# Attention phase, GpSimd prologue: order of the first-step rotary work and the layer-norm powers, with the wait between them

A Trainium2 kernel in raw Bass, reviewed for correctness before it was run.

## The reference

~~~python
import numpy as np
import jax
import jax.numpy as jnp
def _softmax(x, axis=-1):
    return jax.nn.softmax(x, axis=axis)
def _gelu(x):
    return jax.nn.gelu(x, approximate=True)
def _silu(x):
    return jax.nn.silu(x)
def _sigmoid(x):
    return jax.nn.sigmoid(x)
def _layernorm(x, axis=-1, eps=1e-05):
    m = jnp.mean(x, axis=axis, keepdims=True)
    v = jnp.var(x, axis=axis, keepdims=True)
    return (x - m) / jnp.sqrt(v + eps)
def _scatter_add(tgt, idx, src, axis=0):
    return tgt.at[idx].add(src)
def _segment_sum(src, seg, n):
    return jax.ops.segment_sum(src, seg, n)
kernel_name = 'mk_macaron_d1_jaxref_r8_adf06d'
def setup_inputs(seed: int=0):
    np.random.seed(seed)
    _w = jnp.asarray
    def _L0_attn_setup():
        import jax, jax.numpy as jnp
        import numpy as np
        HIDDEN = 256
        NUM_HEADS = 16
        NUM_KV_HEADS = 4
        HEAD_DIM = 128
        ROPE_BASE = 10000.0
        def apply_rope(x):
            B, H, S, D = x.shape
            half = D // 2
            inv_freq = 1.0 / ROPE_BASE ** (jnp.arange(half, dtype=jnp.float32) / half)
            ang = jnp.arange(S, dtype=jnp.float32)[:, None] * inv_freq[None, :]
            cos = jnp.cos(ang).astype(x.dtype)
            sin = jnp.sin(ang).astype(x.dtype)
            x1, x2 = (x[..., :half], x[..., half:])
            return jnp.concatenate([x1 * cos - x2 * sin, x1 * sin + x2 * cos], axis=-1)
        key = jax.random.key(seed)
        ks = jax.random.split(key, 6)
        B, S = (2, 256)
        sd = 1.0 / np.sqrt(HIDDEN)
        x = jax.random.normal(ks[0], (B, S, HIDDEN), dtype=jnp.float32)
        wq = jax.random.normal(ks[1], (NUM_HEADS * HEAD_DIM, HIDDEN), dtype=jnp.float32) * sd
        wk = jax.random.normal(ks[2], (NUM_KV_HEADS * HEAD_DIM, HIDDEN), dtype=jnp.float32) * sd
        wv = jax.random.normal(ks[3], (NUM_KV_HEADS * HEAD_DIM, HIDDEN), dtype=jnp.float32) * sd
        wo = jax.random.normal(ks[4], (HIDDEN, NUM_HEADS * HEAD_DIM), dtype=jnp.float32) * sd
        key_weights = jnp.ones((NUM_HEADS,), dtype=jnp.float32)
        return {'x': x, 'wq': wq, 'wk': wk, 'wv': wv, 'wo': wo, 'key_weights': key_weights}
    _L0_attn_in = _L0_attn_setup()
    def _L0_ffn_setup():
        import jax, jax.numpy as jnp
        import numpy as np
        TOP_K = 2
        EPS = 1e-06
        key = jax.random.key(seed)
        ks = jax.random.split(key, 5)
        B, S, D, E = (4, 256, 256, 8)
        sd = 1.0 / np.sqrt(D)
        return {'x': jax.random.normal(ks[0], (B, S, D), jnp.float32), 'router_w': jax.random.normal(ks[1], (D, E), jnp.float32) * sd, 'router_b': jnp.zeros((E,), jnp.float32), 'expert_w': jax.random.normal(ks[2], (E, D, D), jnp.float32) * sd, 'expert_b': jnp.zeros((E, D), jnp.float32), 'proj_w': jax.random.normal(ks[3], (D, D), jnp.float32) * sd, 'proj_b': jnp.zeros((D,), jnp.float32), 'norm_w': jnp.ones((D,), jnp.float32)}
    _L0_ffn_in = _L0_ffn_setup()
    _d = {'L0_attn_x': _L0_attn_in['x'], 'L0_attn_wq': _L0_attn_in['wq'], 'L0_attn_wk': _L0_attn_in['wk'], 'L0_attn_wv': _L0_attn_in['wv'], 'L0_attn_wo': _L0_attn_in['wo'], 'L0_attn_key_weights': _L0_attn_in['key_weights'], 'L0_ffn_router_w': _L0_ffn_in['router_w'], 'L0_ffn_router_b': _L0_ffn_in['router_b'], 'L0_ffn_expert_w': _L0_ffn_in['expert_w'], 'L0_ffn_expert_b': _L0_ffn_in['expert_b'], 'L0_ffn_proj_w': _L0_ffn_in['proj_w'], 'L0_ffn_proj_b': _L0_ffn_in['proj_b'], 'L0_ffn_norm_w': _L0_ffn_in['norm_w']}
    _x0 = _d['L0_attn_x']
    _d['L0_attn_x'] = jax.random.normal(jax.random.fold_in(jax.random.key(seed), 1), (4, 512, 256), dtype=_x0.dtype)
    del _x0
    return _d
def reference(L0_attn_x, L0_attn_wq, L0_attn_wk, L0_attn_wv, L0_attn_wo, L0_attn_key_weights, L0_ffn_router_w, L0_ffn_router_b, L0_ffn_expert_w, L0_ffn_expert_b, L0_ffn_proj_w, L0_ffn_proj_b, L0_ffn_norm_w):
    def _L0_attn_ref(x, wq, wk, wv, wo, key_weights):
        import jax, jax.numpy as jnp
        import numpy as np
        HIDDEN = 256
        NUM_HEADS = 16
        NUM_KV_HEADS = 4
        HEAD_DIM = 128
        ROPE_BASE = 10000.0
        def apply_rope(x):
            B, H, S, D = x.shape
            half = D // 2
            inv_freq = 1.0 / ROPE_BASE ** (jnp.arange(half, dtype=jnp.float32) / half)
            ang = jnp.arange(S, dtype=jnp.float32)[:, None] * inv_freq[None, :]
            cos = jnp.cos(ang).astype(x.dtype)
            sin = jnp.sin(ang).astype(x.dtype)
            x1, x2 = (x[..., :half], x[..., half:])
            return jnp.concatenate([x1 * cos - x2 * sin, x1 * sin + x2 * cos], axis=-1)
        B, S, _ = x.shape
        g = NUM_HEADS // NUM_KV_HEADS
        scale = HEAD_DIM ** (-0.5)
        q = (x @ wq.T).reshape(B, S, NUM_HEADS, HEAD_DIM).transpose(0, 2, 1, 3)
        k = (x @ wk.T).reshape(B, S, NUM_KV_HEADS, HEAD_DIM).transpose(0, 2, 1, 3)
        v = (x @ wv.T).reshape(B, S, NUM_KV_HEADS, HEAD_DIM).transpose(0, 2, 1, 3)
        q = apply_rope(q)
        k = apply_rope(k)
        k = jnp.repeat(k, g, axis=1)
        v = jnp.repeat(v, g, axis=1)
        k = k * key_weights[None, :, None, None]
        scores = jnp.einsum('bhqd,bhkd->bhqk', q, k) * scale
        causal = jnp.triu(jnp.ones((S, S), dtype=bool), k=1)
        scores = jnp.where(causal, -jnp.inf, scores)
        attn = jax.nn.softmax(scores, axis=-1)
        out = jnp.einsum('bhqk,bhkd->bhqd', attn, v)
        out = out.transpose(0, 2, 1, 3).reshape(B, S, NUM_HEADS * HEAD_DIM)
        return out @ wo.T
    def _L0_ffn_ref(x, router_w, router_b, expert_w, expert_b, proj_w, proj_b, norm_w):
        import jax, jax.numpy as jnp
        import numpy as np
        TOP_K = 2
        EPS = 1e-06
        B, S, D = x.shape
        E = router_b.shape[0]
        logits = jnp.einsum('bsd,de->bse', x, router_w) + router_b
        topk_vals, topk_idx = jax.lax.top_k(logits, TOP_K)
        topk_w = jax.nn.softmax(topk_vals, axis=-1)
        full_w = jnp.sum(jax.nn.one_hot(topk_idx, E, dtype=x.dtype) * topk_w[..., None], axis=-2)
        xf = x.reshape(-1, D)
        h = jnp.einsum('td,edf->etf', xf, expert_w) + expert_b[:, None, :]
        expert_out = jax.nn.silu(h)
        combined = jnp.einsum('etf,te->tf', expert_out, full_w.reshape(-1, E)).reshape(B, S, D)
        out = jnp.einsum('bsd,df->bsf', combined, proj_w) + proj_b
        y = x + out
        rms = jnp.sqrt(jnp.mean(y * y, axis=-1, keepdims=True) + EPS)
        return norm_w * (y / rms)
    x = L0_attn_x
    x = x + 0.5 * _L0_ffn_ref(_layernorm(x, axis=-1), L0_ffn_router_w, L0_ffn_router_b, L0_ffn_expert_w, L0_ffn_expert_b, L0_ffn_proj_w, L0_ffn_proj_b, L0_ffn_norm_w)
    x = x + _L0_attn_ref(_layernorm(x, axis=-1), L0_attn_wq, L0_attn_wk, L0_attn_wv, L0_attn_wo, L0_attn_key_weights)
    x = x + 0.5 * _L0_ffn_ref(_layernorm(x, axis=-1), L0_ffn_router_w, L0_ffn_router_b, L0_ffn_expert_w, L0_ffn_expert_b, L0_ffn_proj_w, L0_ffn_proj_b, L0_ffn_norm_w)
    return x
_drawn_inputs = setup_inputs
def setup_inputs(seed=0):
    import zlib
    import numpy as np
    out = dict(_drawn_inputs(seed))
    spreads = {'L0_attn_key_weights': (1.0, 0.2),
     'L0_ffn_router_b': (0.0, 0.1),
     'L0_ffn_expert_b': (0.0, 0.271),
     'L0_ffn_proj_b': (0.0, 0.1),
     'L0_ffn_norm_w': (1.0, 0.2)}
    factors = {}
    for name, (base, spread) in spreads.items():
        noise = np.random.default_rng([zlib.crc32(name.encode()), seed]).standard_normal(out[name].shape)
        drawn = base * np.exp(spread * noise) if base else spread * noise
        out[name] = jnp.asarray(drawn.astype(out[name].dtype))
    for name, factor in factors.items():
        out[name] = (out[name] * factor).astype(out[name].dtype)
    return out
~~~

## The kernel before

This version passed the check below.

Parts that the change does not touch are left out, as marked.

~~~python
from contextlib import ExitStack
import numpy as np
import concourse.bass as bass
from concourse import mybir
F32 = mybir.dt.float32
F32R = mybir.dt.float32r
U32 = mybir.dt.uint32
ALU = mybir.AluOpType
ACT = mybir.ActivationFunctionType
P = 128
D = 256
C = D // P
BATCH, SEQ = 4, 512
TOKENS = BATCH * SEQ
TILES = TOKENS // P
BT = SEQ // P
HEADS, KV, HD = 16, 4, 128
G = HEADS // KV
NR = G + 1
E = 8
LN_EPS = 1e-5
RMS_EPS = 1e-6
QKV = (G + 2) * HD
GW = C * QKV + G * D
COLS = C * E + C * D + E * C
ROWS = 2 * D + 2 * E + HEADS
BIG = 1e30
ROPE_BASE = 10000.0
# ... lines 29 to 34 left out
def ffn_phase(nc, tag, d, shared, step_sems, passed, first, split, out):
    x, ident, z, zh, zl, e_raw, wa_hi, wa_lo, cosT, sinT, ga, gb, gc, vT = shared
    raw_done, vt_done, wb_in, swap_in = step_sems
    with ExitStack() as ctx:
        def sb(name, shape, dt=F32):
            return ctx.enter_context(nc.sbuf_tensor(f"{tag}_{name}", shape, dt))
        def ps(name, shape):
            return ctx.enter_context(nc.psum_tensor(f"{tag}_{name}", shape, F32))
        def sem(name):
            return ctx.enter_context(nc.semaphore(f"{tag}_{name}"))
# ... lines 45 to 100 left out
        RING = len(ex_ps)
# ... lines 102 to 104 left out
        SUMS = (1, 2, 3, 5, 7)
        ACC = C * len(SUMS)
        PAIRS = C * 2
        GATE = 20
        LAST = BATCH - 1
# ... lines 110 to 170 left out
        def _(pool):
# ... lines 172 to 175 left out
            pool.tensor_tensor(warm[:, 1], warm[:, 0], mhalf[:], ALU.pow).then_inc(half_set, 1)
            def rstd(j):
                pool.wait_ge(ln_var, j - J0 + 1)
                pool.tensor_tensor(rs[:], ve[:], mhalf[:], ALU.pow).then_inc(rstd_done, 1)
# ... lines 180 to 198 left out
            def body(i, prev, more):
                if more or first:
                    rstd(i + 1)
                if prev:
                    inverse_rms(i - 1)
# ... lines 204 to 222 left out
            if first:
                rstd(0)
            pool.wait_ge(rows_in, 16)
            residual(0)
# ... lines 227 to 230 left out
            if first:
                rstd(BATCH + 1)
            for u in range(2):
                pool.wait_ge(rms, LAST + u + 1)
# ... lines 235 to 599 left out
                    expert(i, 0)
                    logits_back(i)
                    expert(i, 1)
                else:
                    expert(i, 0)
                    pe.wait_ge(r_split, 3)
                    router(i)
                    expert(i, 1)
                    logits_back(i)
                if prev:
                    expert(i, 2)
                weights_T(i)
                if prev:
                    project(i - 1)
                else:
                    pe.wait_ge(pick_done, 1)
                select(i, 0, prev)
                if not prev:
                    expert(i, 2)
                expert(i, 3)
                select(i, 1, prev)
                if more or first:
                    transpose_z(i + 1)
                select(i, 2, prev)
                expert(i, 4)
                select(i, 3, prev)
                expert(i, 5)
                select(i, 4, prev)
                expert(i, 6)
                select(i, 5, prev)
                select(i, 6, prev)
                expert(i, 7)
                select(i, 7, prev)
            if first:
                pe.wait_ge(ident_in, 16)
                transpose_z(0)
                pe.wait_ge(r_split, 3)
            body(0, False, True)
            pe.wait_ge(p_split, 1)
            with pe.Fori(1, LAST) as i:
                body(i, True, True)
            body(LAST, True, False)
            if first:
                pe.wait_ge(wa_in, 32)
                pe.wait_ge(zlo_done, C * (BATCH + 1))
                step_project(0)
                step_project(1)
            project(LAST)
            if first:
                transpose_z(BATCH + 1)
                pe.wait_ge(wb_in, 32)
                for k in range(2, NR + 1):
                    step_project(k)
def attention_phase(nc, d, shared, step_sems, passed, split):
    x, ident, z, zh, zl, _, wa_hi, wa_lo, cosT, sinT, ga, gb, gc, vT = shared
    raw_done, vt_done, wb_in, swap_in = step_sems
    wb, raw, swap = step_buffers(ga, gb, gc)
    with ExitStack() as ctx:
        def sb(name, shape, dt=F32):
            return ctx.enter_context(nc.sbuf_tensor(f"at_{name}", shape, dt))
        def ps(name, shape):
            return ctx.enter_context(nc.psum_tensor(f"at_{name}", shape, F32))
        def sem(name):
            return ctx.enter_context(nc.semaphore(f"at_{name}"))
        STEPS = KV * BATCH
        OFF = [P * (i * (i + 1) // 2) for i in range(BT)]
        TRI = OFF[-1] + BT * P
        QT = (3, 2, 0, 1)
        FILL = (((0, 0, 4 * P),), ((1, 0, 3 * P), (3, 3 * P, P)), ((2, 0, 2 * P),))
        NF = len(FILL)
        FCOL, FLEN = (0, SEQ, 2 * SEQ), (SEQ, SEQ, 2 * P)
        mask = sb("mask", [P, SEQ])
        st, mv, ve, rs = sb("st", [P, BT, 6]), sb("mv", [P, 3, BT, 2]), sb("ve", [P, 3, BT]), sb("rs", [P, 3, BT])
        mhalf, warm = sb("mhalf", [P, BT]), sb("warm", [P, BT])
        wa = (wa_hi, wa_lo)
        wo = [sb(f"wo{n}", [P, G, D], F32R) for n in range(2)]
        rot = [sb(f"rot{n}", [P, SEQ]) for n in range(2)]
        kh, kl = sb("kh", [P, 2, SEQ], F32R), sb("kl", [P, 2, SEQ], F32R)
        qh, ql = sb("qh", [P, G, SEQ], F32R), sb("ql", [P, G, SEQ], F32R)
        vh, vl = sb("vh", [P, BT, HD], F32R), sb("vl", [P, BT, HD], F32R)
        sm = [sb(f"sm{n}", [P, TRI]) for n in range(2)]
        pr = [sb(f"pr{n}", [P, TRI]) for n in range(2)]
        low, tot, inv = ([sb(f"{n}{k}", [P, BT]) for k in range(2)] for n in ("low", "tot", "inv"))
        pth = [sb(f"pth{n}", [P, TRI], F32R) for n in range(2)]
        ptl = [sb(f"ptl{n}", [P, TRI], F32R) for n in range(2)]
        oh, ol = sb("oh", [P, G, SEQ], F32R), sb("ol", [P, G, SEQ], F32R)
        pj = [ps(f"pj{n}", [P, SEQ]) for n in range(2)]
        sc = [ps(f"sc{n}", [P, SEQ]) for n in range(3)]
        pt = [ps(f"pt{n}", [P, SEQ]) for n in range(2)]
        o_ps = ps("o", [P, SEQ])
        PLACE = {3: (0, 0), 2: (1, 0), 0: (1, 3 * P), 1: (2, 0)}
        mask_in, wa_in, wo_in = (sem(n) for n in ("mask_in", "wa_in", "wo_in"))
        ln_stats, ln_aggr, ln_var, rstd_done, z_done = (sem(n) for n in ("ln_stats", "ln_aggr", "ln_var", "rstd_done", "z_done"))
        half_set = sem("half_set")
        tz_done, zhi_done, zlo_done = (sem(n) for n in ("tz_done", "zhi_done", "zlo_done"))
        pj_ready, sc_ready, pt_ready, o_ready = (sem(n) for n in ("pj_ready", "sc_ready", "pt_ready", "o_ready"))
        qh_done, vh_done, vl_done = (sem(n) for n in ("qh_done", "vh_done", "vl_done"))
        ex_done, hi_done, lo_done, oh_done, ol_done = (sem(n) for n in ("ex_done", "hi_done", "lo_done", "oh_done", "ol_done"))
        mx_done, inv_done, nm_done, xu_done = (sem(n) for n in ("mx_done", "inv_done", "nm_done", "xu_done"))
        sin_done, sum_done, ql_done, early = (sem(n) for n in ("sin_done", "sum_done", "ql_done", "early"))
        NORMS = ((0, BATCH - 2, pj), (1, BATCH - 1, pj), (2, 0, sc[:2]))
        EARLY = 3
        WA0 = 32
        LO0 = 2
        OL0 = 1
        K, Q0, V, Q1, VT, Q2, Q3 = range(7)
        BANK = {K: 0, Q0: 1, V: 0, Q1: 1, VT: 0, Q2: 1, Q3: 1}
        OUT_BANK = (1, 0)
        QFILL = (K, Q0, Q1, Q2, Q3)
        NEXT = (Q1, V, "W0", "W1", Q2, Q3, "K", "Q0", VT)
        BEFORE = 3
        FULL, BASE = len(NEXT), BEFORE + len(NEXT) - 2
        TAIL = BASE + FULL * (STEPS - 3)
        def proj_fill(t, k):
            if isinstance(t, int) and t == 0:
                return BEFORE
            if k in (K, Q0):
                if isinstance(t, int) and t < 3:
                    return 1 + k if t == 1 else BEFORE + 5 + k
                return BASE + FULL * (t - 3) + 7 + k
            if isinstance(t, int) and t == 1:
                return BEFORE + 1 + [Q1, V, Q2, Q3, None, None, VT].index(k)
            if isinstance(t, int) and t == STEPS - 1 and k == VT:
                return TAIL + FULL - 2
            return BASE + FULL * (t - 2) + 1 + NEXT.index(k)
        def out_fill(s, u):
            if isinstance(s, int) and s >= STEPS - 2:
                return TAIL + FULL - 2 + 2 * (s - (STEPS - 2)) + u + 1
            return BASE + FULL * s + 3 + u
        block = ctx.enter_context(nc.Block())
        @block.sync
        def _(sp):
            def load_proj(g, to, cols, done):
                for n in range(2):
                    src = split[bass.ds(g, 1), n, :, 0:C * QKV].rearrange("o p (c n) -> (o p) c n", c=C)
                    sp.dma_start(to[n][:, :, :].bitcast(F32), src[:, :, cols]).then_inc(done, 16)
            def load_wo(g):
                for n in range(2):
                    sp.dma_start(wo[n][:].rearrange("p h n -> p (h n)").bitcast(F32),
                                 split[bass.ds(g, 1), n, :, C * QKV:GW].rearrange("o p n -> (o p) n")).then_inc(wo_in, 16)
            FIRST, LATER = slice(0, 2 * HD), slice(2 * HD, QKV)
            def swaps(s, new_wo=None, new_proj=None):
                for r in range(NR):
                    sp.wait_ge(raw_done, NR * s + r + 1).then_inc(passed, 1)
                    sp.dma_start(swap[r][0:HD // 2, :], raw[r][HD // 2:HD, :]).then_inc(swap_in[r], 16)
                    sp.dma_start(swap[r][HD // 2:HD, :], raw[r][0:HD // 2, :]).then_inc(swap_in[r], 16)
                    if r == 1 and new_proj is not None:
                        load_proj(new_proj, wa, FIRST, wa_in)
                    if r == 3 and new_wo is not None:
                        load_wo(new_wo)
                    if r == NR - 1 and new_proj is not None:
                        load_proj(new_proj, wb, LATER, wb_in)
            sp.dma_start(mask[:], d["mask"]).then_inc(mask_in, 16)
            load_wo(0)
            with sp.Fori(1, BATCH - 1) as s:
                swaps(s)
            swaps(BATCH - 1, new_proj=1)
            with sp.Fori(1, KV - 1) as g:
                swaps(BATCH * g)
                swaps(BATCH * g + 1, new_wo=g)
                swaps(BATCH * g + 2)
                swaps(BATCH * g + 3, new_proj=g + 1)
            last = BATCH * (KV - 1)
            swaps(last)
            swaps(last + 1, new_wo=KV - 1)
            with sp.Fori(last + 2, STEPS) as s:
                swaps(s)
        @block.gpsimd
        def _(pool):
            def rest(s, r):
                pool.wait_ge(qh_done, NR * s + r + 1)
                to, lead = ((kl, kh) if r == 0 else (ql, qh))
                k = bass.ds(s % 2, 1) if r == 0 else slice(r - 1, r)
                pool.tensor_tensor(to[:, k, :], rot[r % 2][:].unsqueeze(1), lead[:, k, :].bitcast(F32),
                                   ALU.subtract).then_inc(ql_done, 1)
            def rotate(s, r):
                if r >= 2:
                    pool.wait_ge(ql_done, NR * s + r - 1)
                elif not (isinstance(s, int) and s == 0):
                    pool.wait_ge(ql_done, NR * s)
                pool.wait_ge(raw_done, NR * s + r + 1)
                pool.tensor_tensor(rot[r % 2][:], raw[r], cosT[:], ALU.mult)
                pool.wait_ge(swap_in[r], 32 * s + 32)
                pool.tensor_tensor(swap[r], swap[r], sinT[:], ALU.mult).then_inc(sin_done, 1)
                pool.wait_ge(sin_done, NR * s + r + 1)
                if isinstance(s, int) and s == 0 and r == EARLY:
                    pool.wait_ge(qh_done, EARLY)
                pool.tensor_tensor(rot[r % 2][:], rot[r % 2][:], swap[r], ALU.add).then_inc(sum_done, 1)
            def rstd(k):
                pool.wait_ge(ln_var, k + 1)
                pool.tensor_tensor(rs[:, k], ve[:, k], mhalf[:], ALU.pow).then_inc(rstd_done, 1)
            def rope(s):
                rotate(s, 0)
                for r in range(1, NR):
                    rest(s, r - 1)
                    rotate(s, r)
            pool.memset(mhalf[:], -0.5).then_inc(half_set, 1)
            pool.wait_ge(half_set, 1)
            pool.sem_inc(sin_done, EARLY)
            rotate(0, EARLY)
            rstd(0)
            rstd(1)
            for r in range(EARLY + 1, NR):
                rest(0, r - 1)
                rotate(0, r)
            with pool.Fori(1, STEPS) as s:
                rest(s - 1, NR - 1)
                rope(s)
            rest(STEPS - 1, NR - 1)
            rstd(2)
        @block.vector
        def _(dve):
            dve.sem_inc(wa_in, WA0)
            dve.sem_inc(lo_done, LO0)
            dve.sem_inc(ol_done, OL0)
            def norm_stats(k, b, banks):
                if k == 2:
                    dve.wait_ge(xu_done, 2 * (STEPS - BATCH + b + 1))
                for t in range(BT):
                    dve.bn_stats(st[:, t, :], x[:, b * BT + t, :]).then_inc(ln_stats, 1)
                dve.wait_ge(ln_stats, k * BT + BT)
                for t in range(BT):
                    dve.bn_aggr(mv[:, k, t, :], st[:, t, :]).then_inc(ln_aggr, 1)
                dve.wait_ge(ln_aggr, k * BT + BT)
                dve.tensor_scalar(ve[:, k], mv[:, k, :, 1], LN_EPS, None, ALU.add).then_inc(ln_var, 1)
            def norm_rows(k, b, banks):
                dve.wait_ge(rstd_done, k + 1)
                if k == 1:
                    dve.wait_ge(tz_done, C)
                for t in range(BT):
                    dve.tensor_scalar(z[:, t, :], x[:, b * BT + t, :], mv[:, k, t, 0:1], rs[:, k, t:t + 1],
                                      ALU.subtract, ALU.mult).then_inc(z_done, 1)
            def z_rest(k, b, banks):
                for c in range(C):
                    dve.wait_ge(zhi_done, C * k + c + 1)
                    to = slice(b * SEQ, (b + 1) * SEQ)
                    dve.tensor_tensor(zl[:, c, to], banks[c][:], zh[:, c, to].bitcast(F32), ALU.subtract).then_inc(zlo_done, 1)
            def mask_min(n, h):
                for k, i in enumerate(QT):
                    bank, col = PLACE[i]
                    if k == 0 and not (isinstance(n, int) and n < 2):
                        dve.wait_ge(ex_done, BT * (n - 1)).then_inc(passed, 1)
                    if col == 0:
                        dve.wait_ge(sc_ready, 3 * n + bank + 1).then_inc(passed, 1)
                    w = (i + 1) * P
                    dve.tensor_tensor_reduce(out=sm[h % 2][:, OFF[i]:OFF[i] + w], in0=sc[bank][:, col:col + w],
                                             in1=mask[:, SEQ - w:SEQ], scale=1.0, scalar=3e38, op0=ALU.add, op1=ALU.min,
                                             accum_out=low[h % 2][:, i:i + 1]).then_inc(mx_done, 1)
            def normalise(n, h):
                dve.wait_ge(ex_done, BT * n + BT)
                dve.reciprocal(inv[h % 2][:], tot[h % 2][:]).then_inc(inv_done, 1)
                dve.wait_ge(inv_done, n + 1)
                for i in range(BT):
                    a = pr[h % 2][:, OFF[i]:OFF[i] + (i + 1) * P]
                    dve.tensor_scalar(a, a, inv[h % 2][:, i:i + 1], None, ALU.mult).then_inc(nm_done, 1)
            def prob_rest(n, h, k):
                dve.wait_ge(hi_done, NF * n + k + 1)
                cols = slice(FCOL[k], FCOL[k] + FLEN[k])
                dve.tensor_tensor(ptl[h % 2][:, cols], pt[(NF * h + k) % 2][:, 0:FLEN[k]], pth[h % 2][:, cols].bitcast(F32),
                                  ALU.subtract).then_inc(lo_done, 1)
            def out_rest(n, h):
                dve.wait_ge(oh_done, n + 1)
                dve.tensor_tensor(ol[:, h, :], o_ps[:], oh[:, h, :].bitcast(F32), ALU.subtract).then_inc(ol_done, 1)
            def value_rest(s):
                dve.wait_ge(vh_done, s + 1)
                dve.tensor_tensor(vl[:].rearrange("p t d -> p (t d)"), pj[BANK[VT]][:],
                                  vh[:].rearrange("p t d -> p (t d)").bitcast(F32), ALU.subtract).then_inc(vl_done, 1)
            def add_output(s, part=0):
                for u in range(2):
                    dve.wait_ge(pj_ready, out_fill(s, u) + 2 * part)
                    xb = x[:, bass.ds((s % BATCH) * BT + 2 * u, 2), :]
                    dve.tensor_tensor(xb, pj[OUT_BANK[u]][:].rearrange("p (t d) -> p t d", t=2), xb, ALU.add).then_inc(xu_done, 1)
            def step(s, first, last):
                for h in range(G):
                    n = G * s + h
                    h1, h2 = (h + 1) % G, (h + 2) % G
                    more1, more2 = not last or h + 1 < G, not last or h + 2 < G
                    if more2:
                        mask_min(n + 2, h2)
                    if more1:
                        prob_rest(n + 1, h1, 0)
                        prob_rest(n + 1, h1, 1)
                    if first and h == 0:
                        norm_rows(*NORMS[0])
                    if more2:
                        normalise(n + 2, h2)
                    if h == 0 and not first:
                        add_output(s - 1)
                    if h == G - 1 and last:
                        add_output(s)
                    out_rest(n, h)
                    if h == G - 1 and not last:
                        value_rest(s + 1)
                    if more1:
                        prob_rest(n + 1, h1, 2)
                    if first and h < 2:
                        z_rest(*NORMS[h])
                        if h == 0:
                            norm_rows(*NORMS[1])
                    if last and h == 1:
                        norm_stats(*NORMS[2])
                        norm_rows(*NORMS[2])
                    if last and h == 2:
                        z_rest(*NORMS[2])
            def early_cos(r):
                dve.wait_ge(raw_done, r + 1)
                dve.tensor_tensor(rot[r % 2][:], raw[r], cosT[:], ALU.mult).then_inc(early, 1)
            def early_sum(r):
                dve.wait_ge(swap_in[r], 32)
                dve.tensor_tensor(swap[r], swap[r], sinT[:], ALU.mult).then_inc(early, 1)
                dve.wait_ge(early, 2 * r + 2)
                dve.tensor_tensor(rot[r % 2][:], rot[r % 2][:], swap[r], ALU.add).then_inc(sum_done, 1)
            def early_rest(r):
                to, lead = (kl[:, 0, :], kh[:, 0, :]) if r == 0 else (ql[:, r - 1, :], qh[:, r - 1, :])
                dve.wait_ge(qh_done, r + 1)
                dve.tensor_tensor(to, rot[r % 2][:], lead.bitcast(F32), ALU.subtract).then_inc(ql_done, 1)
            early_cos(0)
            early_sum(0)
            early_cos(1)
            early_sum(1)
            early_rest(0)
            early_rest(1)
            dve.wait_ge(ql_done, 1)
            early_cos(2)
            early_sum(2)
            early_rest(2)
            dve.wait_ge(mask_in, 16)
            mask_min(0, 0)
            norm_stats(*NORMS[0])
            normalise(0, 0)
            mask_min(1, 1)
            prob_rest(0, 0, 0)
            prob_rest(0, 0, 1)
            norm_stats(*NORMS[1])
            normalise(1, 1)
            prob_rest(0, 0, 2)
            value_rest(0)
            step(0, True, False)
            with dve.Fori(1, STEPS - 1) as s:
                step(s, False, False)
            step(STEPS - 1, False, True)
            add_output(STEPS - 1, 1)
        @block.scalar
        def _(act):
            def z_lead(k, b, banks):
                for c in range(C):
                    act.wait_ge(tz_done, C * k + c + 1)
                    act.activation(zh[:, c, b * SEQ:(b + 1) * SEQ], banks[c][:], ACT.Copy).then_inc(zhi_done, 1)
            def raw_out(s, r):
                if not (isinstance(s, int) and s == 0):
                    act.wait_ge(sum_done, NR * (s - 1) + r + 1)
                act.wait_ge(pj_ready, proj_fill(s, QFILL[r]))
                act.activation(raw[r], pj[BANK[QFILL[r]]][:], ACT.Copy).then_inc(raw_done, 1)
            def rotated_lead(s, r):
                act.wait_ge(sum_done, NR * s + r + 1)
                to = kh[:, bass.ds(s % 2, 1), :] if r == 0 else qh[:, r - 1:r, :]
                act.activation(to, rot[r % 2][:].unsqueeze(1), ACT.Copy).then_inc(qh_done, 1)
            def value_out(s):
                act.wait_ge(pj_ready, proj_fill(s, V))
                act.activation(vT[:], pj[BANK[V]][:], ACT.Copy).then_inc(vt_done, 1)
            def value_lead(s):
                act.wait_ge(pj_ready, proj_fill(s, VT))
                act.activation(vh[:].rearrange("p t d -> p (t d)"), pj[BANK[VT]][:], ACT.Copy).then_inc(vh_done, 1)
            def exps(n, h, tiles=QT):
                for i in tiles:
                    k = QT.index(i)
                    act.wait_ge(mx_done, BT * n + k + 1)
                    if k == 0 and not (isinstance(n, int) and n < 2):
                        act.wait_ge(pt_ready, NF * (n - 1))
                    cols = slice(OFF[i], OFF[i] + (i + 1) * P)
                    act.activation(pr[h % 2][:, cols], sm[h % 2][:, cols], ACT.Exp, bias=low[h % 2][:, i:i + 1],
                                   scale=-1.0, accum_out=tot[h % 2][:, i:i + 1]).then_inc(ex_done, 1)
            def prob_lead(n, h, k):
                act.wait_ge(pt_ready, NF * n + k + 1)
                cols = slice(FCOL[k], FCOL[k] + FLEN[k])
                act.activation(pth[h % 2][:, cols], pt[(NF * h + k) % 2][:, 0:FLEN[k]], ACT.Copy).then_inc(hi_done, 1)
            def out_lead(n, h):
                act.wait_ge(o_ready, n + 1)
                act.activation(oh[:, h, :], o_ps[:], ACT.Copy).then_inc(oh_done, 1)
            def step(s, first, ahead):
                for h in range(G):
                    n = G * s + h
                    h1, h2 = (h + 1) % G, (h + 2) % G
                    more1, more2 = ahead or h + 1 < G, ahead or h + 2 < G
                    if more2:
                        exps(n + 2, h2, QT[:1])
                    if more1:
                        prob_lead(n + 1, h1, 0)
                    if more2:
                        exps(n + 2, h2, QT[1:2])
                    if more1:
                        prob_lead(n + 1, h1, 1)
                    if h == 0 and ahead:
                        raw_out(s + 1, 2)
                        value_out(s + 1)
                    if more2:
                        exps(n + 2, h2, QT[2:])
                    if h in (1, 2) and ahead:
                        raw_out(s + 1, h + 2)
                    if h == G - 1 and ahead == 2:
                        raw_out(s + 2, 0)
                        raw_out(s + 2, 1)
                    if h == 0 and ahead:
                        if not first:
                            rotated_lead(s + 1, 0)
                        rotated_lead(s + 1, 1)
# ... lines 1006 to 1038 left out
        def _(pe):
# ... lines 1040 to 1090 left out
            def scores(n, s, h):
                pe.wait_ge(ql_done, NR * s + h + 2)
                key_row = bass.ds(s % 2, 1)
                for i in QT:
# ... lines 1095 to 1197 left out
def macaron_kernel(nc, d, out):
    with ExitStack() as ctx:
        shared = [ctx.enter_context(nc.sbuf_tensor(name, shape, dt)) for name, shape, dt in (
# ... lines 1201 to 1214 left out
        step_sems = [ctx.enter_context(nc.semaphore(n)) for n in
# ... lines 1216 to 1218 left out
        passed = ctx.enter_context(nc.semaphore("passed"))
        split = nc.dram_tensor("attn_split", [KV, 2, P, GW], F32, kind="Internal").ap()
# ... lines 1221 to 1240 left out
def kernel(**inputs):
# ... lines 1242 to 1264 left out
    d = {k: nc.dram_tensor(f"in_{k}", v.shape, mybir.dt.from_np(v.dtype), kind="ExternalInput").ap() for k, v in arrays.items()}
    out = nc.dram_tensor("out_x", (TOKENS, D), F32, kind="ExternalOutput").ap()
# ... lines 1267 to 1270 left out
~~~

## The change

The GpSimd stream used to compute the first two layer-norm reciprocal roots before it finished the rotary embedding of step 0, so the last two query heads waited for VectorE's statistics. The change finishes `rest(0, 3)` and `rotate(0, 4)` first and runs `rstd(0)` and `rstd(1)` afterwards, just ahead of the main loop. A wait on `ql_done` for `EARLY` keeps GpSimd's share of that count behind the three increments VectorE makes. PE can then start the scores of heads 2 and 3 sooner, and the arithmetic stays the same.

~~~diff
--- before.py
+++ after.py
@@ -796,13 +796,14 @@
             pool.memset(mhalf[:], -0.5).then_inc(half_set, 1)
             pool.wait_ge(half_set, 1)
             pool.sem_inc(sin_done, EARLY)
             rotate(0, EARLY)
-            rstd(0)
-            rstd(1)
+            pool.wait_ge(ql_done, EARLY)
             for r in range(EARLY + 1, NR):
                 rest(0, r - 1)
                 rotate(0, r)
+            rstd(0)
+            rstd(1)
             with pool.Fori(1, STEPS) as s:
                 rest(s - 1, NR - 1)
                 rope(s)
             rest(STEPS - 1, NR - 1)
~~~

## The check

The check is the build for the chip, then a run in the instruction-level simulator with its race detector on. The run must end, and the outputs must be finite and agree with the reference within bounds. The ways it can end:

A. it passes
B. a data race: two accesses to the same memory (SBUF, PSUM or DRAM) that nothing orders, a PSUM bank conflict among them
C. a semaphore race: a wait that different increments can meet, or an increment or clear that is not ordered with a wait and can change what the wait sees
D. deadlock or hang: instructions wait on each other for ever, whether the build finds the cycle, the simulator stops, or the run times out
E. NaN or inf turns up in an output or on the way
F. wrong values: finite, but they differ from the reference by more than the check allows
G. a read of memory that was never written or still holds another tile's data, or an access out of bounds
H. the build refuses the kernel: no space, an operand or instruction that the hardware rules do not allow, or a check of the builder such as low-precision accumulation
I. the chip stops the program with an error

## The review, before the run

With `EARLY = 3` and `NR = 5` the loop `range(EARLY + 1, NR)` has one trip. The new GpSimd order is `rotate(0,3)`, wait `ql_done >= 3`, `rest(0,3)`, `rotate(0,4)`, `rstd(0)`, `rstd(1)`, then the unchanged `Fori`. Only `rest(0,3)` and `rotate(0,4)` lose a predecessor, namely the `ln_var >= 1` and `>= 2` waits.

**`ql_done`, two producers.** VectorE adds three, in `early_rest(0..2)`; GpSimd adds the rest. PE's `scores` waits for `NR * s + h + 2`, so heads 0 and 1 need 2 and 3, which must be VectorE's increments. The old order guaranteed this through `ln_var`, because `norm_stats` follows `early_rest(2)` on VectorE. Without a replacement, `rest(0,3)` could supply the third count while `early_rest(2)` was pending. `rotate(0,3)` waits for `ql_done >= 2` and `qh_done >= 3`, and neither covers `early_rest(2)`. The added `pool.wait_ge(ql_done, EARLY)` closes the gap: before it GpSimd has added nothing, so 3 means all three VectorE writes. VectorE's own `dve.wait_ge(ql_done, 1)` is likewise met only by its own increments.

**`sum_done`, two producers.** VectorE's three come first. GpSimd's fourth sits behind `pool.wait_ge(qh_done, EARLY)`, and ScalarE reaches 3 there only after `sum_done >= 3`. The fifth, from `rotate(0,4)`, follows in program order. Safe.

**`sin_done`.** It is seeded with 3; `rotate(0,3)` makes 4 and `rotate(0,4)` makes 5. Each wait equals the new count. `rstd` does not touch it.

**`rot[0]`.** `rotate(0,4)` overwrites what `early_rest(2)` and `rotated_lead(0,2)` read. The first is covered by `ql_done >= 3`, the second by `qh_done >= 3`.

**`rot[1]`.** `rest(0,3)` reads GpSimd's own sum. The Trainium skill's GPSIMD Engine Reference says consecutive Pool instructions are not a barrier between cores. Here `qh_done >= 4` orders the pair through ScalarE, which itself waited for `sum_done >= 4`.

**`raw[4]`, `swap[4]`.** `rotate(0,4)` keeps its waits `raw_done >= 5` and `swap_in[4] >= 32`. SP's `swaps` here start at step 1, so step 0's data belongs to the earlier phase. ScalarE refills `raw[4]` only after `sum_done >= 5`, and SP refills `swap[4]` only after that copy.

**`ql[:, 2]`.** This is its first write of the phase. Later rewrites come after the loop entry, where GpSimd has passed the same waits as before.

**`rs`, `ve`.** `rstd` still waits for `ln_var >= k + 1`, and `norm_rows` still waits for `rstd_done >= k + 1`.

**Deadlock.** GpSimd now needs `rotated_lead(0,3)` before it serves `rstd(0)`. The only visible consumer of `rstd_done` is `norm_rows`. In `step(0, True, False)` the first `norm_rows` stands after `mask_min(2, 2)`, which needs `scores(2)`, hence `ql_done >= 4`, hence `rest(0,3)` and `rotated_lead(0,3)`. The lead therefore already had to precede `norm_rows(0)` in the passing version. The VectorE work up to `norm_stats(1)` ran before `rest(0,3)` in the old order, so it does not depend on it. `rotate(0,4)` needs nothing from the norms. No cycle appears.

**Least trust: ordering lost by other engines.** Formerly `ql_done >= 4` also told PE that VectorE had finished `mask_min(1, 1)` and two `prob_rest` calls. If `scores(2)` relied on that to reuse the `sc` banks, it would now race. The body of `scores` is not shown in full. However, each call fills all three banks, and `scores(1)` needs only `ql_done >= 3`, which precedes `mask_min(0, 0)` on VectorE. In steps 1 and up GpSimd's `rest` carries no news of the `mask_min` call just before the `scores` call that waits for it. An explicit bank wait must therefore exist for `n = 1` and in the loop, and a gap at `n = 2` alone is unlikely. The visible `exps` and `mask_min` use their own `pt_ready`, `mx_done` and `ex_done` waits.

Shapes, dtypes, allocations and arithmetic are unchanged, so build refusals, NaN and wrong values have no new source.

A 93%, B 2%, C 2%, D 2%, E 0.2%, F 0.3%, G 0.2%, H 0.2%, I 0.1%.

Forecast: A

## The result

The version passed the check.

## An earlier try

An earlier version of this change failed with a semaphore race:

~~~text
SemaphoreRace: Pool (I-2363) increments semaphore 203:at_ql_done from 3 to 4 and is not ordered after PE (I-3518)'s wait for it >= 3, which can be met by DVE (I-2492) (incremented it to 3) and also by this update: on hardware the wait may pass after either.
~~~

From that version to this one:

~~~diff
--- before.py
+++ after.py
@@ -791,18 +791,19 @@
             def rope(s):
                 rotate(s, 0)
                 for r in range(1, NR):
                     rest(s, r - 1)
                     rotate(s, r)
             pool.memset(mhalf[:], -0.5).then_inc(half_set, 1)
             pool.wait_ge(half_set, 1)
             pool.sem_inc(sin_done, EARLY)
             rotate(0, EARLY)
+            pool.wait_ge(ql_done, EARLY)
             for r in range(EARLY + 1, NR):
                 rest(0, r - 1)
                 rotate(0, r)
             rstd(0)
             rstd(1)
             with pool.Fori(1, STEPS) as s:
                 rest(s - 1, NR - 1)
                 rope(s)
             rest(STEPS - 1, NR - 1)
~~~

## Which parts matter

Each of these was run through the same check:

- the change without its part at lines 800 to 801 (from `rstd(0)`) of the kernel before: read memory that it had not written, or went out of bounds ("RuntimeError: Attempt to read data for sbuf tensor at_rs (id: 72) accessed memory that's potentially conflicting with /   - f1_e_hi (line 40, ")
- the change without its part at lines 805 to 805 (from `with pool.Fori(1, STEPS) as s:`) of the kernel before: deadlocked ("DeadlockException: Deadlock detected! / simulate(): machine quiescent with 20 timeline(s) still parked — deadlock: /   core 0 I-2097: parked on SemWait { wait: SyncWait { sync_type: semaphore, id: 100, ant_name: Some("raw_done"), wait_mode: sem_ge_reg, wait_value: None, wait_reg: Some("SP_tmp_2095") }, receive_overhead_ns: 0 }")

## Why

**The shared count `ql_done`.** Two engines add to it in step 0. VectorE's `early_rest(0)`, `early_rest(1)` and `early_rest(2)` add one each, and GpSimd's `rest(0, 3)` and `rest(0, 4)` add the fourth and fifth. PE reads it in `scores` as `pe.wait_ge(ql_done, NR * s + h + 2)`. For step 0 and head 1 that is 3, meaning the key row and heads 0 and 1, all written by VectorE.

In the kernel before, `rstd(0)` and `rstd(1)` stood ahead of `rest(0, 3)`. Their `ln_var` waits are met by `norm_stats`, which VectorE reaches only after `early_rest(2)`. They therefore also ordered GpSimd's first increment after VectorE's third.

The earlier try moved both calls and put nothing in their place. What remained in `rotate(0, 3)` to order it after VectorE was `ql_done >= 2` and `qh_done >= 3`. The second count says that ScalarE has copied row 2's rotated value, and `early_rest(2)` waits for that same count. GpSimd could then supply the third increment itself. The tool reported this: PE's wait for 3 "can be met by DVE (I-2492) (incremented it to 3) and also by this update". On that path PE could start head 1 before `ql[:, 1, :]` was written.

The added `pool.wait_ge(ql_done, EARLY)` removes it. GpSimd has added nothing at that point in the printed code, so 3 is VectorE's three. GpSimd's increment still need not follow PE's wait, but it can no longer be the one that meets it. This line is the only difference between the failing try and the passing version.

**`rot[0]`.** `rotate(0, 4)` overwrites the buffer that `early_rest(2)` reads. Its own wait is `ql_done >= 3`. Without the added line, `rest(0, 3)` could have supplied the third count there too, leaving the overwrite unordered. The tool stopped at the semaphore race, so this second effect was not run.

**The move is one deletion and one insertion.** Without the deletion (and so without the wait put in its place), `rstd(0)` and `rstd(1)` run twice. That makes `rstd_done` 4 before the loop. `norm_rows` for `k = 2` waits for 3, so nothing holds it until `rstd(2)` writes `rs[:, 2]`. The run failed on a read of `at_rs`, whose bytes the message connects with `f1_e_hi`. The message does not name the column, so the link to `rs[:, 2]` comes from the counts.

Without the insertion, neither call remains before the loop. VectorE's first `norm_rows`, in `step(0, True, False)`, waits for `rstd_done >= 1`. The only increment left is `rstd(2)`, the last call of the GpSimd stream. It waits for `ln_var >= 3`, whose third increment comes from `norm_stats(*NORMS[2])` in the last step, later in VectorE's own order. The run deadlocked. The timeline shown is parked on `raw_done` with an SP register, which fits an engine stalled behind that cycle; the other parked timelines are not printed.

**The later position of `rstd` is safe.** In `step(0, True, False)`, `norm_rows(*NORMS[0])` comes after `mask_min(2, 2)`, which already needs scores that use head 2 and so `rest(0, 3)`. `rotate(0, 4)` uses no norm result.

The runs do not show whether the change saves time. How `scores` protects its `sc` banks is also not visible in the printed lines; the pass with the race detector on is the evidence there.

## On a chip

The orderings argued here rest on semaphore waits and program order in the code, not on simulated timing, but no run on a chip is shown and no gain in time was measured. The Trainium skill's GPSIMD Engine Reference warns that consecutive Pool instructions are no barrier between cores; the code answers this for `rest(0, 3)` with its `qh_done` wait, and the element-wise work in `rotate` keeps to the same partitions. Neither point has been confirmed by a run on a chip.

## The review in hindsight

The forecast was right. The deciding step was to ask what `ln_var` had been ordering besides the layer norm. The review found that without a replacement `rest(0,3)` "could supply the third count while `early_rest(2)` was pending", and the earlier try failed exactly so. It then checked that GpSimd adds nothing before the new wait, which is why 3 can only mean VectorE's three increments.

The deadlock argument also holds: it showed that `rest(0,3)` and its lead already had to come before the first `norm_rows`. The worry about the `sc` banks was a fair inference about lines that are left out, and the pass gave it no support.

One place was thin. For `rot[0]` the review says the first reader "is covered by `ql_done >= 3`" without saying that the wait inside `rotate(0,4)` is not enough alone. GpSimd's own `rest(0,3)` could help to meet it, so the added earlier wait is what makes it sound.

## What to carry to other kernels

When a wait is moved later in one engine's stream, list every ordering it gave the instructions that now run before it, not only the data it names. Where two engines add to one counter, check that the later producer cannot add before the earlier one has finished its share; here a wait on that same counter, before the later producer's first increment, gave that order. When a call that increments a semaphore is moved, count the increments before each wait: one copy too many can let a later wait pass early, and one missing can deadlock.
